# A change to a kernel

A Trainium2 kernel in raw Bass. Each change is traced through the code before it is run; then its result is given, and at the end why.

## The kernel

This version passes the check below. Parts that the changes do not touch are left out, as marked.

~~~python
from contextlib import ExitStack
import concourse.bass as bass
from concourse import mybir
F32 = mybir.dt.float32
U32 = mybir.dt.uint32
ALU = mybir.AluOpType
ACT = mybir.ActivationFunctionType
AX = mybir.AxisListType.X
P = 128
W = 128
TI = 4
NI = P // TI
IC = 4
NK = NI // IC
TC = TI * IC
CW = TC * W
IW = TI * W
XR = 4
NO = 3
HEADS = 8
E = 64
K = 8
EPS_C, EPS_O, EPS_T = 1e-6, 1e-5, 1e-5
SI = 8
NS = NI // SI
SW = SI * TI // 2 * P
HID = 512
HC = HID // P
L_LOAD, L_BNA, L_RA, L_NMU, L_U, L_TRU, L_UT, L_GRAM = 0, 6, 10, 11, 12, 14, 15, 16
S_G, S_A1, S_ATT, S_WP, S_MT = 48, 50, 51, 53, 54
L_MY, L_BNO, L_RO, L_Y, L_BETA, L_ACC = 55, 56, 57, 59, 60, 64
L_BNZ, L_STORE, L_RZ, L_ZN = 67, 67, 71, 72
L_TRZ, L_ZT, L_LOG, L_LTE = 73, 74, 75, 76
L_MAX, L_MAXI, L_EXP = 85, 87, 88
S_CAND, S_CROSS, S_TOP, S_TEXP, S_FIN = 112, 113, 114, 115, 116
S_GATH, S_POOL, STEP = 71, 73, 1
def program(nc, x, wq, bq, wk, bk, wv, wo, gamma, beta, gate_w, gate_b, w1, w2, out):
    NB = x.shape[0]
    HW = x.shape[2] * x.shape[3]
    SCALE = float(HW) ** -0.5
    LAST = NB + 3
# ... lines 42 to 45 left out
    with ExitStack() as ctx:
        def sb(name, shape, dt=F32):
            return ctx.enter_context(nc.sbuf_tensor(name, shape, dt))
        def bank(name):
            return ctx.enter_context(nc.psum_tensor(name, [P, 512], F32))
        def sem(name):
            return ctx.enter_context(nc.semaphore(name))
        U = sb("U", [P, 2, NK, CW])
        xa = sb("xa", [P, XR, CW])
        UT = sb("UT", [P, 2, IW])
        zT = sb("zT", [P, 3, IW])
        zn = sb("zn", [P, 2, IW])
        LTS = sb("LTS", [P, 2, SW])
# ... lines 59 to 76 left out
        At, WPs = Gs, A1s
        mx = sb("mx", [P, 3])
        MT = sb("MT", [P, 2, P])
        stO = sb("stO", [P, 2, 2 * TI, 3])
        sO = sb("sO", [P, 2 * TI]); rO = sb("rO", [P, 2, 2 * TI])
        stZ = sb("stZ", [P, 2, TC, 3])
        sZ = sb("sZ", [P, TC]); rZ = sb("rZ", [P, 2, TC])
        CD = sb("CD", [P, 2, 2 * NS * K + NS])
        CI = sb("CI", [P, 2, NS * K], U32)
        NM = sb("NM", [P, 2, NS])
        ci = sb("ci", [P, 3, NS * K], U32)
        soff = sb("soff", [P, NS * K])
        XV = sb("XV", [P, 2, NS * K]); XT = sb("XT", [P, 2, NS * K]); XS = sb("XS", [P, 2, NS])
        tv = sb("tv", [P, K]); tp = sb("tp", [P, K], U32); tpf = sb("tpf", [P, K]); ng = sb("ng", [P, 1])
        pos = sb("pos", [P, 2 * NS * K])
        hot = sb("hot", [P, K, 2 * NS * K])
        tok8 = sb("tok8", [P, K]); e8 = sb("e8", [P, K]); eL = sb("eL", [P, 2, NS])
        sm = sb("sm", [P, 2 + 2 * NS])
        top8 = sb("top8", [P, K])
        TV = sb("TV", [P, NB * 4])
        TK = sb("TK", [P, NB * 4])
        halves = [U[:, h, :, :].rearrange("p k n -> p (k n)") for h in range(2)]
        used = [0, 0]
        def place(h, *dims, dt=F32, parts=P):
            n = 1
            for d in dims:
                n *= d
            assert used[h] + n <= NK * CW, (h, used)
            v = halves[h][0:parts, used[h]:used[h] + n]
            used[h] += n
            if dt is not F32:
                v = v.bitcast(dt)
            if len(dims) == 2:
                return v.rearrange("p (a b) -> p a b", a=dims[0])
            if len(dims) == 3:
                return v.rearrange("p (a b c) -> p a b c", a=dims[0], b=dims[1])
            return v
        EQ = place(0, NB, 4, P)
        D = place(0, 2, 4, P)
        first = place(0, 2, 4, P)
        before = place(0, P)
        fold = place(0, E)
        FW = place(0, 2, 4, E)
        allone = place(0, P)
        wvb = place(0, 2, 4); nfirst = place(0, 2, 4)
        idx = place(0, NB, 4, dt=U32)
        idxs = place(0, NB, 4, dt=U32)
        rowf = place(0, NB, 4); boff = place(0, NB)
        stR = place(0, 2, 4, 3); vR = place(0, 2, 4); sR = place(0, 2, 4); rR = place(0, 2, 4)
        PT = place(0, E, NB)
        b1s = place(1, HID, parts=E); b2s = place(1, W, parts=E)
        b1T = place(1, HC, E); b2T = place(1, E)
        HB = place(1, 2, HC * NB); HT = place(1, 2, HC * NB)
        OT = place(1, NB, 2, E)
        V = place(1, 2, 4, W)
        CS = 4
        C = place(1, CS, 4, W)
        WR = 8
        wring = place(1, WR, 2 * HID)
        R = xa[:, :, :].rearrange("p a (b j w) -> p (a b) j w", j=4, w=W)
# ... lines 137 to 139 left out
        O = [bank(f"O{i}") for i in range(NO)]
        s_const = sem("s_const"); s_iota = sem("s_iota"); s_eps = sem("s_eps"); s_setup = sem("s_setup"); s_wtp = sem("s_wtp"); s_wtc = sem("s_wtc")
        s_x = [sem(f"s_x{i}") for i in range(XR)]
        s_acc = [sem(f"s_acc{i}") for i in range(2 * NK)]
        s_store = [sem(f"s_store{i}") for i in range(2 * NK)]
        s_setup_dve = sem("s_setup_dve")
        names = ("a_bn a_ln a_rstd a_nmu u_ready tru ut_ready gram g_copied a1 a1s att att_s "
                 "nmx pexp prs p_ready wp wps mt mt_ready my o_bn o_ln o_r scaled y gb "
                 "z_bn z_ln z_r zn trz zt_ready lg lt_done seg_v seg_i seg_nm seg_exp "
                 "tick c1 cand cross crossed t1 t2 texp fin").split()
        S = {n: sem("s_" + n) for n in names}
        s_tail = sem("s_tail"); s_prep = sem("s_prep"); s_bias = sem("s_bias")
        s_rows = [sem(f"s_rows{i}") for i in range(4)]; s_sc = [sem(f"s_sc{i}") for i in range(CS)]
        s_w = [sem(f"s_w{i}") for i in range(WR)]
        tnames = ("rowf idx diag row eq fst nf idxs rbn rvar rln rr wv cen fw pmm p_done "
                  "bt btc h hb ht o ot xt v cmm c").split()
        R_ = {n: sem("r_" + n) for n in tnames}
        def val(b):
            c, it = b
            return c if it is None else it * 2 + c
        def cnt(b, per, extra):
            c, it = b
            base = c * per + extra
            return base if it is None else it * (2 * per) + base
        def item(b, t, lag, per=1):
            c, it = b
            off, i = divmod(t - lag, NI)
            if it is None and not 0 <= c + off < NB:
                return None
            return ((c + off, it), i // per) if i % per == 0 else None
        def pair_of(b, t, lag):
            r = item(b, t, lag)
            return (r[0], r[1] // 2) if r and r[1] % 2 == 1 else None
        def late(b, t, start):
            c, it = b
            n, rest = divmod((c - NB) * NI + t - start, STEP)
            return n if it is None and rest == 0 and 0 <= n < NB else None
        def wait(eng, s, value):
            if not (isinstance(value, int) and value <= 0):
                eng.wait_ge(s, value)
        def dma_uses(b, extra=0):
            c, it = b
            base = 16 * (c // 2 + 1 + extra)
            return base if it is None else it * 16 + base
        def bodies(eng, body):
            for c in range(LAST):
                body((c, None))
        def chunk(b, k):
            return U[:, b[0] % 2, k, :]
        def utile(b, i, j):
            o = (i % IC) * IW + j * W
            return U[:, b[0] % 2, i // IC, o:o + W]
        def pair(ap, n):
            return ap[:, 2 * n * W:(2 * n + 2) * W].rearrange("p (h w) -> p w h", h=2)
        NCONST = 16 * 11
        block = ctx.enter_context(nc.Block())
        @block.sync
        def _(sp):
# ... lines 198 to 229 left out
            def weights(e, n, s, first):
                if not first:
                    sp.wait_ge(R_["o"], n - WR + 1)
                sp.dma_start(wring[:, s:s + 1, 0:HID], w1v[0:W, bass.ds(e, 1), :]).then_inc(s_w[s], 16)
                sp.dma_start(wring[:, s, HID:2 * HID].rearrange("p (a c o) -> p a c o", a=1, c=HC),
                             w2v[:, bass.ds(e, 1), :, :]).then_inc(s_w[s], 16)
            for s in range(WR):
                weights(s, s, s, True)
# ... lines 238 to 243 left out
        def _(pool):
# ... lines 245 to 251 left out
            gp.affine_select(out=ident[:, :], in_=ident[:, :], compare_op=ALU.not_equal, fill=1.0, base=0,
                             pattern=[[-1, P]], channel_multiplier=1).then_inc(s_iota, 1)
            hd = P // HEADS
            mv = mask[:, :].rearrange("p (h d) -> p h d", d=hd)
            gp.affine_select(out=mv, in_=mv, compare_op=ALU.is_ge, fill=-1e30, base=0,
                             pattern=[[-hd, HEADS], [0, hd]], channel_multiplier=1).then_inc(s_iota, 1)
            for g in range(2):
                pv = pick[:, g, :].rearrange("p (r e) -> p r e", r=2)
                gp.affine_select(out=pv, in_=pv, compare_op=ALU.not_equal, fill=1.0, base=-g * E,
                                 pattern=[[0, 2], [-1, E]], channel_multiplier=1).then_inc(s_iota, 1)
            pool.wait_ge(s_iota, 7)
            gp.affine_select(out=mv, in_=mv, compare_op=ALU.is_ge, fill=-1e30, base=hd - 1,
                             pattern=[[hd, HEADS], [0, hd]], channel_multiplier=-1).then_inc(s_iota, 1)
            for g in range(2):
                pool.wait_ge(s_iota, 8 + g)
                gp.iota(soff[g * E:(g + 1) * E, :].rearrange("p (s k) -> p s k", k=K),
                        pattern=[[SI * TI, NS], [0, K]], base=g * TI, channel_multiplier=0,
                        allow_small_or_imprecise_dtypes=True).then_inc(s_iota, 1)
            pool.wait_ge(s_iota, 10)
            gp.iota(pos[:, :], pattern=[[1, 2 * NS * K]], base=0, channel_multiplier=0,
                    allow_small_or_imprecise_dtypes=True).then_inc(s_iota, 1)
            pool.wait_ge(s_const, NCONST)
            bet_b = bet[:, :].unsqueeze(1).to_broadcast([P, TI, W])
            def rows(a, i):
                o = i % IC * IW
                return chunk(a, i // IC)[:, o:o + IW].rearrange("p (h w) -> p h w", w=W)
            def gather(n):
                if n == 0:
# ... lines 280 to 285 left out
                    gp.affine_select(out=before, in_=before, compare_op=ALU.is_gt, fill=0.0,
                                     base=0, pattern=[[-1, P]], channel_multiplier=1).then_inc(s_prep, 1)
                pool.wait_ge(R_["idx"], n + 1)
                wait(pool, R_["rbn"], n - 3)
                for j in range(4):
                    gp.indirect_dma_start(out=R[:, n, j, :], out_offset=None, in_=rows_v,
                                          in_offset=bass.IndirectOffsetOnAxis(ap=idx[:, n, j:j + 1], axis=0),
                                          ).then_inc(s_rows[n % 4], 16)
            def body(b):
                for t in range(NI):
                    if r := item(b, t, L_NMU, IC):
                        a, k = r
                        pool.wait_ge(S["a_rstd"], cnt(a, NK, k + 1))
                        wait(pool, S["u_ready"], cnt(a, NI, IC * (k - 1)))
                        gp.tensor_tensor(nA[:, k % 2, :], stA[:, k % 2, :, 1], rA[:, k % 2, :], ALU.mult).then_inc(S["a_nmu"], 1)
                        pool.wait_ge(S["a_nmu"], cnt(a, 2 * NK, 2 * k + 1))
                        gp.tensor_scalar(nA[:, k % 2, :], nA[:, k % 2, :], -1.0, None, ALU.mult).then_inc(S["a_nmu"], 1)
                    if r := item(b, t, L_BETA):
                        a, i = r
# ... lines 305 to 345 left out
        def _(act):
# ... lines 347 to 349 left out
            def body(b):
                for t in range(NI):
# ... lines 352 to 370 left out
                    if r := pair_of(b, t, L_RO):
                        a, p = r
                        act.wait_ge(S["o_bn"], cnt(a, NI, 2 * p + 2))
                        sc.activation(sO[:, :], stO[:, p % 2, :, 2], ACT.Ln, scale=1.0 / W, bias=eps[:, 1:2]).then_inc(S["o_ln"], 1)
                        act.wait_ge(S["o_ln"], cnt(a, NI // 2, p + 1))
                        wait(act, S["y"], cnt(a, NI, 2 * p - 2))
                        sc.activation(rO[:, p % 2, :], sO[:, :], ACT.Exp, scale=-0.5).then_inc(S["o_r"], 1)
                    if r := item(b, t, L_RA, IC):
                        a, k = r
                        act.wait_ge(S["a_bn"], cnt(a, NI, IC * k + IC))
                        sc.activation(sA[:, :], stA[:, k % 2, :, 2], ACT.Ln, scale=1.0 / W, bias=eps[:, 0:1]).then_inc(S["a_ln"], 1)
                        act.wait_ge(S["a_ln"], cnt(a, NK, k + 1))
                        wait(act, S["a_nmu"], cnt(a, 2 * NK, 2 * (k - 1)))
                        sc.activation(rA[:, k % 2, :], sA[:, :], ACT.Exp, scale=-0.5).then_inc(S["a_rstd"], 1)
                    if r := item(b, t, L_U):
                        a, i = r
# ... lines 387 to 395 left out
                    if r := item(b, t, L_RZ, IC):
                        a, k = r
                        act.wait_ge(S["z_bn"], cnt(a, NI, IC * k + IC))
                        sc.activation(sZ[:, :], stZ[:, k % 2, :, 2], ACT.Ln, scale=1.0 / W, bias=eps[:, 2:3]).then_inc(S["z_ln"], 1)
                        act.wait_ge(S["z_ln"], cnt(a, NK, k + 1))
                        wait(act, S["zn"], cnt(a, NI, IC * (k - 1)))
                        sc.activation(rZ[:, k % 2, :], sZ[:, :], ACT.Exp, scale=-0.5).then_inc(S["z_r"], 1)
                    if r := item(b, t, L_EXP, SI):
                        a, s = r
                        act.wait_ge(S["seg_nm"], cnt(a, NS, s + 1))
                        sc.activation(LTS[:, s % 2, :], LTS[:, s % 2, :], ACT.Exp, bias=NM[:, a[0] % 2, s:s + 1],
                                      accum_out=CD[:, a[0] % 2, 2 * NS * K + s:2 * NS * K + s + 1]).then_inc(S["seg_exp"], 1)
                    if (r := item(b, t, S_ATT, NI)):
                        a, _ = r
                        act.wait_ge(S["nmx"], cnt(a, 1, 1))
                        sc.activation(At[:, :], At[:, :], ACT.Exp, bias=mx[:, 0:1],
                                      accum_out=mx[:, 1:2]).then_inc(S["pexp"], 1)
                    if (r := item(b, t, S_TEXP, NI)):
                        a, _ = r
                        act.wait_ge(S["t1"], cnt(a, 4, 4))
                        sc.activation(e8[:, :], tv[:, :], ACT.Exp, bias=ng[:, 0:1])
                        sc.activation(eL[:, :, :], XV[:, :, 0:NS * K:K], ACT.Exp, bias=ng[:, 0:1]).then_inc(S["texp"], 1)
                    if (n := late(b, t, S_POOL)) is not None:
                        act.wait_ge(R_["rvar"], n + 1)
                        sc.activation(sR[:, n % 2, :], vR[:, n % 2, :], ACT.Ln).then_inc(R_["rln"], 1)
                        act.wait_ge(R_["rln"], n + 1)
                        sc.activation(rR[:, n % 2, :], sR[:, n % 2, :], ACT.Exp, scale=-0.5).then_inc(R_["rr"], 1)
                    if (n := late(b, t, S_POOL + 1)) is not None:
                        act.wait_ge(R_["pmm"], n + 1)
                        sc.activation(PT[:, :, n:n + 1], O[n % 2][:, 0:E].unsqueeze(2), ACT.Copy).then_inc(R_["p_done"], 1)
            bodies(act, body)
            with act.Fori(0, E // 2) as g:
                for q in range(2):
                    n = g * 2 + q
                    act.wait_ge(R_["hb"], n + 1)
                    sc.activation(HT[:, q, :], HB[:, q, :], ACT.Gelu).then_inc(R_["ht"], 1)
            for n in range(NB):
                act.wait_ge(R_["cmm"], n + 1)
                wait(act, s_sc[n % CS], n // CS * 64)
                sc.activation(C[:, n % CS, :, :].rearrange("p j w -> p (j w)"), O[n % 2][:, :], ACT.Copy).then_inc(R_["c"], 1)
        @block.tensor
        def _(pe):
# ... lines 438 to 446 left out
            def product(a, i):
                if i == 0:
                    pe.wait_ge(S["mt_ready"], cnt(a, 1, 1))
                wait(pe, S["scaled"], cnt(a, NI, i - NO + 1 if i >= NO else (-1, 0, -2)[i]))
                o = i % IC * IW
                te.matmul(O[i % NO][:, :], MT[:, a[0] % 2, :], chunk(a, i // IC)[:, o:o + IW],
                          start=True, stop=True).then_inc(S["my"], 1)
            def body(b):
                for t in range(NI):
# ... lines 456 to 483 left out
                        for j in range(TI):
                            v = UT[:, i % 2, j * W:(j + 1) * W]
                            last = te.matmul(G[:, 0:P], v, v, start=(i == 0 and j == 0), stop=(i == NI - 1 and j == TI - 1))
                        last.then_inc(S["gram"], 1)
                    if (r := item(b, t, S_CROSS, NI)):
                        a, _ = r
                        pe.wait_ge(S["cand"], cnt(a, 1, 1))
                        pe.wait_ge(S["seg_exp"], cnt(a, NS, NS))
                        c, it = a
                        pe.wait_ge(S["mt_ready"], cnt(a, 1, 2 if it is not None else min(2, NB - c)))
                        n = 2 * NS * K + NS
                        for g in range(2):
                            last = te.matmul(MB[:, g * n:(g + 1) * n], pick[:, g, :], CD[:, a[0] % 2, :], start=True, stop=True)
                        last.then_inc(S["cross"], 1)
                    if (r := item(b, t, S_A1, NI)):
                        a, _ = r
                        pe.wait_ge(S["g_copied"], cnt(a, 1, 1))
                        wait(pe, S["crossed"], cnt(a, 1, -1))
                        wait(pe, S["mt_ready"], cnt(a, 1, 0))
                        te.matmul(MB[:, 0:P], Gs[:, :], wT[:, 1, :], start=True, stop=True).then_inc(S["a1"], 1)
# ... lines 504 to 508 left out
                    if (r := item(b, t, S_WP, NI)):
                        a, _ = r
                        pe.wait_ge(S["p_ready"], cnt(a, 1, 1))
                        te.matmul(MB[:, 0:P], At[:, :], wT[:, 2, :], start=True, stop=True).then_inc(S["wp"], 1)
                    if (r := item(b, t, S_MT, NI)):
                        a, _ = r
                        pe.wait_ge(S["wps"], cnt(a, 1, 1))
                        te.matmul(MB[:, 0:P], wvn[:, :], WPs[:, :], start=True, stop=True).then_inc(S["mt"], 1)
                    if (n := late(b, t, S_POOL)) is not None:
                        pe.wait_ge(R_["diag"], n + 1)
                        wait(pe, R_["eq"], n - 1)
                        te.matmul((G, O[2])[n % 2][:, :], allone, D[:, n % 2, :, :].rearrange("p j w -> p (j w)"),
                                  start=True, stop=True).then_inc(R_["row"], 1)
                    if (n := late(b, t, S_POOL + 1)) is not None:
                        pe.wait_ge(R_["fw"], n + 1)
                        wait(pe, R_["p_done"], n - 1)
                        for j in range(4):
                            last = te.matmul(O[n % 2][:, 0:E], R[:, n, j, :], FW[:, n % 2, j, :], start=(j == 0), stop=(j == 3))
# ... lines 527 to 535 left out
            def hidden(n, s, uses):
                pe.wait_ge(s_w[s], uses)
                for c in range(HC):
                    last = te.matmul((G, O[2])[s % 2][:, c * NB:(c + 1) * NB], wring[:, s, c * P:(c + 1) * P],
                                     PT[:, bass.ds(n, 1), :], start=True, stop=True)
                last.then_inc(R_["h"], 1)
            def output(n, s):
                pe.wait_ge(R_["ht"], n + 1)
                wait(pe, R_["ot"], n - 1)
                for c in range(HC):
                    last = te.matmul((T0, T1)[s % 2][:, 0:NB], wring[:, s, HID + c * P:HID + (c + 1) * P],
                                     HT[:, s % 2, c * NB:(c + 1) * NB], start=(c == 0), stop=(c == HC - 1))
                last.then_inc(R_["o"], 1)
# ... lines 549 to 558 left out
            def turn(n):
                te.transpose((T0, T1)[n % 2][:, 0:P], OT[:, n, :, :].rearrange("p g e -> p (g e)"), ident[:, :]).then_inc(R_["xt"], 1)
# ... lines 561 to 571 left out
        def _(dve):
# ... lines 573 to 575 left out
            def link(ins):
                chain[0] += 1
                ins.then_inc(s_setup_dve, 1)
                dve.wait_ge(s_setup_dve, chain[0])
# ... lines 580 to 588 left out
            def body(b):
                for t in range(NI):
# ... lines 591 to 594 left out
                    if r := item(b, t, L_BNO):
# ... lines 596 to 603 left out
                        ve.tensor_tensor(chunk(a, i // IC)[:, o:o + IW].rearrange("p (h w) -> p h w", w=W),
                                         O[i % NO][:, :].rearrange("p (h w) -> p h w", w=W),
                                         gam[:, :].unsqueeze(1).to_broadcast([P, TI, W]), ALU.mult).then_inc(S["scaled"], 1)
                    if (r := item(b, t, S_TOP, NI)):
                        a, _ = r
                        dve.wait_ge(S["cross"], cnt(a, 1, 1))
                        n = 2 * NS * K + NS
                        mv = MB[:, 0:2 * n].rearrange("p (g n) -> p g n", g=2)
                        ve.tensor_copy(XV[:, :, :], mv[:, :, 0:NS * K])
                        ve.tensor_copy(XT[:, :, :], mv[:, :, NS * K:2 * NS * K])
                        ve.tensor_copy(XS[:, :, :], mv[:, :, 2 * NS * K:n]).then_inc(S["crossed"], 1)
                        dve.wait_ge(S["crossed"], cnt(a, 1, 1))
                        xv = XV[:, :, :].rearrange("p g n -> p (g n)")
                        dve.sem_inc(S["tick"], 1)
                        ve.max(tv[:, :], xv).then_inc(S["t1"], 1)
                        dve.wait_ge(S["t1"], cnt(a, 4, 1))
                        ve.tensor_scalar(ng[:, :], tv[:, 0:1], -1.0, None, ALU.mult)
                        dve.sem_inc(S["tick"], 1)
                        ve.max_index(tp[:, :], tv[:, :], xv).then_inc(S["t1"], 1)
                        dve.wait_ge(S["t1"], cnt(a, 4, 2))
                        ve.tensor_copy(tpf[:, :], tp[:, :]).then_inc(S["t1"], 1)
                        dve.wait_ge(S["t1"], cnt(a, 4, 3))
                        M = 2 * NS * K
                        ve.tensor_tensor(hot[:, :, :], pos[:, :].unsqueeze(1).to_broadcast([P, K, M]),
                                         tpf[:, :].unsqueeze(2).to_broadcast([P, K, M]), ALU.is_equal).then_inc(S["t1"], 1)
                    if (r := item(b, t, S_A1, NI)):
                        a, _ = r
                        dve.wait_ge(S["a1"], cnt(a, 1, 1))
                        ve.tensor_copy(A1s[:, :], MB[:, 0:P]).then_inc(S["a1s"], 1)
                    if (r := item(b, t, S_ATT, NI)):
                        a, _ = r
                        dve.wait_ge(S["att"], cnt(a, 1, 1))
                        ve.scalar_tensor_tensor(At[:, :], MB[:, 0:P], SCALE, mask[:, :], ALU.mult, ALU.add).then_inc(S["att_s"], 1)
                        dve.wait_ge(S["att_s"], cnt(a, 1, 1))
                        ve.tensor_reduce(mx[:, 0:1], At[:, :], AX, ALU.max, negate=True).then_inc(S["nmx"], 1)
                    if (r := item(b, t, S_ATT + 1, NI)):
                        a, _ = r
                        dve.wait_ge(S["pexp"], cnt(a, 1, 1))
                        ve.reciprocal(mx[:, 2:3], mx[:, 1:2]).then_inc(S["prs"], 1)
                        dve.wait_ge(S["prs"], cnt(a, 1, 1))
                        ve.tensor_scalar(At[:, :], At[:, :], mx[:, 2:3], None, ALU.mult).then_inc(S["p_ready"], 1)
                    if (r := item(b, t, S_WP, NI)):
                        a, _ = r
                        dve.wait_ge(S["wp"], cnt(a, 1, 1))
                        ve.tensor_copy(WPs[:, :], MB[:, 0:P]).then_inc(S["wps"], 1)
                    if (r := item(b, t, S_MT, NI)):
                        a, _ = r
                        dve.wait_ge(S["mt"], cnt(a, 1, 1))
                        ve.tensor_copy(MT[:, a[0] % 2, :], MB[:, 0:P]).then_inc(S["mt_ready"], 1)
                    if r := item(b, t, L_BNA):
                        a, i = r
                        k = i // IC
                        if i % IC == 0:
                            c, it = a
                            base = 16 * (2 * c + k // XR + 1)
                            dve.wait_ge(s_x[k % XR], base if it is None else it * 64 + base)
                            wait(dve, S["a_nmu"], cnt(a, 2 * NK, 2 * (k - 1)))
                        for n in range(TI // 2):
# ... lines 662 to 674 left out
                    if r := item(b, t, L_MAX, SI):
                        a, s = r
                        q = a[0] % 2
                        dve.wait_ge(S["lt_done"], cnt(a, NI // 2, (SI * s + SI) // 2))
                        if s == 0:
                            wait(dve, S["cross"], cnt(a, 1, -1))
                        dve.sem_inc(S["tick"], 1)
                        ve.max(CD[:, q, s * K:(s + 1) * K], LTS[:, s % 2, :]).then_inc(S["seg_v"], 1)
                    if (r := item(b, t, L_MAXI, SI)):
                        a, s = r
                        q = a[0] % 2
                        dve.wait_ge(S["seg_v"], cnt(a, NS, s + 1))
                        dve.sem_inc(S["tick"], 1)
                        ve.max_index(CI[:, q, s * K:(s + 1) * K], CD[:, q, s * K:(s + 1) * K], LTS[:, s % 2, :]).then_inc(S["seg_i"], 1)
                        ve.tensor_scalar(NM[:, q, s:s + 1], CD[:, q, s * K:s * K + 1], -1.0, None, ALU.mult).then_inc(S["seg_nm"], 1)
                    if (r := item(b, t, S_CAND, NI)):
                        a, _ = r
                        q = a[0] % 2
                        dve.wait_ge(S["seg_i"], cnt(a, NS, NS))
                        ve.tensor_scalar(ci[:, 0, :], CI[:, q, :], P - 1, 7, ALU.bitwise_and, ALU.logical_shift_left)
                        ve.tensor_scalar(ci[:, 1, :], CI[:, q, :], 7, None, ALU.logical_shift_right)
                        ve.tensor_scalar(ci[:, 2, :], CI[:, q, :], 9, 2, ALU.logical_shift_right, ALU.logical_shift_left).then_inc(S["c1"], 1)
                        dve.wait_ge(S["c1"], cnt(a, 3, 1))
                        tk = CD[:, q, NS * K:2 * NS * K]
                        ve.tensor_tensor(tk, ci[:, 0, :], ci[:, 1, :], ALU.add).then_inc(S["c1"], 1)
                        dve.wait_ge(S["c1"], cnt(a, 3, 2))
                        ve.tensor_tensor(tk, tk, ci[:, 2, :], ALU.add).then_inc(S["c1"], 1)
                        dve.wait_ge(S["c1"], cnt(a, 3, 3))
                        ve.tensor_tensor(tk, tk, soff[:, :], ALU.add).then_inc(S["cand"], 1)
                    if (r := item(b, t, S_TOP + 1, NI)):
                        a, _ = r
                        M = 2 * NS * K
                        dve.wait_ge(S["t1"], cnt(a, 4, 4))
                        xt = XT[:, :, :].rearrange("p g n -> p (g n)").unsqueeze(1).to_broadcast([P, K, M])
                        ve.tensor_tensor(hot[:, :, :], hot[:, :, :], xt, ALU.mult).then_inc(S["t2"], 1)
                        dve.wait_ge(S["t2"], cnt(a, 5, 1))
                        ve.tensor_reduce(tok8[:, :], hot[:, :, :], AX, ALU.add).then_inc(S["t2"], 1)
                    if (r := item(b, t, S_FIN, NI)):
                        a, _ = r
                        dve.wait_ge(S["texp"], cnt(a, 1, 1))
                        ve.tensor_tensor(sm[:, 2:2 + 2 * NS], eL[:, :, :].rearrange("p g n -> p (g n)"),
                                         XS[:, :, :].rearrange("p g n -> p (g n)"), ALU.mult).then_inc(S["t2"], 1)
                        dve.wait_ge(S["t2"], cnt(a, 5, 3))
                        ve.tensor_reduce(sm[:, 0:1], sm[:, 2:2 + 2 * NS], AX, ALU.add).then_inc(S["t2"], 1)
                        dve.wait_ge(S["t2"], cnt(a, 5, 4))
                        ve.reciprocal(sm[:, 1:2], sm[:, 0:1]).then_inc(S["t2"], 1)
                        dve.wait_ge(S["t2"], cnt(a, 5, 5))
                        bv = val(a)
                        for g in range(2):
                            h = slice(g * E, (g + 1) * E)
                            ve.tensor_scalar(TV[h, bass.ds(bv * 4, 4)], e8[h, g * 4:g * 4 + 4], sm[h, 1:2], None, ALU.mult)
                            last = ve.tensor_copy(TK[h, bass.ds(bv * 4, 4)], tok8[h, g * 4:g * 4 + 4])
                        last.then_inc(S["fin"], 1)
                    if (n := late(b, t, S_GATH)) is not None:
                        if n == 0:
                            dve.wait_ge(s_prep, 4)
                            ve.tensor_tensor(fold, ident[:, 0:E], ident[:, E:2 * E], ALU.add)
                        dve.wait_ge(S["fin"], n + 1)
                        ve.tensor_scalar(rowf[:, n, :], TK[:, n * 4:n * 4 + 4], boff[:, n:n + 1], None, ALU.add).then_inc(R_["rowf"], 1)
                        dve.wait_ge(R_["rowf"], n + 1)
                        ve.tensor_copy(idx[:, n, :], rowf[:, n, :]).then_inc(R_["idx"], 1)
                    if (n := late(b, t, S_POOL)) is not None:
                        q = n % 2
                        ve.tensor_tensor(D[:, q, :, :], ident[:, :].unsqueeze(1).to_broadcast([P, 4, P]),
                                         TK[:, n * 4:n * 4 + 4].unsqueeze(2).to_broadcast([P, 4, P]), ALU.mult).then_inc(R_["diag"], 1)
                        dve.wait_ge(s_rows[n % 4], n // 4 * 64 + 64)
                        for m in range(2):
                            last = ve.bn_stats(stR[:, q, 2 * m:2 * m + 2, :].rearrange("p n s -> p (n s)"),
                                               R[:, n, 2 * m:2 * m + 2, :].rearrange("p h w -> p w h"))
                        last.then_inc(R_["rbn"], 1)
                        dve.wait_ge(R_["rbn"], n + 1)
                        ve.tensor_scalar(vR[:, q, :], stR[:, q, :, 2], 1.0 / W, EPS_T, ALU.mult, ALU.add).then_inc(R_["rvar"], 1)
                        ve.tensor_tensor(R[:, n, :, :], R[:, n, :, :], stR[:, q, :, 1].unsqueeze(2).to_broadcast([P, 4, W]),
                                         ALU.subtract).then_inc(R_["cen"], 1)
                        dve.wait_ge(R_["rr"], n + 1)
                        ve.tensor_tensor(wvb[:, q, :], TV[:, n * 4:n * 4 + 4], rR[:, q, :], ALU.mult).then_inc(R_["wv"], 1)
                        dve.wait_ge(R_["wv"], n + 1)
                        wait(dve, R_["pmm"], n - 1)
                        ve.tensor_tensor(FW[:, q, :, :], fold.unsqueeze(1).to_broadcast([P, 4, E]),
                                         wvb[:, q, :].unsqueeze(2).to_broadcast([P, 4, E]), ALU.mult).then_inc(R_["fw"], 1)
                    if (n := late(b, t, S_POOL + 1)) is not None:
                        q = n % 2
                        dve.wait_ge(R_["row"], n + 1)
                        ve.tensor_tensor(EQ[:, n, :, :], (G, O[2])[n % 2][:, :].rearrange("p (j w) -> p j w", j=4),
                                         TK[:, n * 4:n * 4 + 4].unsqueeze(2).to_broadcast([P, 4, P]), ALU.is_equal).then_inc(R_["eq"], 1)
                        dve.wait_ge(R_["eq"], n + 1)
                        ve.tensor_tensor(first[:, q, :, :], EQ[:, n, :, :], before.unsqueeze(1).to_broadcast([P, 4, P]),
                                         ALU.mult).then_inc(R_["fst"], 1)
                        dve.wait_ge(R_["fst"], n + 1)
                        ve.tensor_reduce(nfirst[:, q, :], first[:, q, :, :], AX, ALU.add).then_inc(R_["nf"], 1)
                        dve.wait_ge(R_["nf"], 2 * n + 1)
                        ve.tensor_scalar(nfirst[:, q, :], nfirst[:, q, :], 0.5, float(1 << 20), ALU.is_gt, ALU.mult).then_inc(R_["nf"], 1)
                        dve.wait_ge(R_["nf"], 2 * n + 2)
                        ve.tensor_tensor(idxs[:, n, :], nfirst[:, q, :], rowf[:, n, :], ALU.add).then_inc(R_["idxs"], 1)
            bodies(dve, body)
            dve.wait_ge(R_["bt"], 1)
# ... lines 771 to 773 left out
            def hidden(n, s):
                dve.wait_ge(R_["h"], n + 1)
                ve.tensor_tensor(HB[:, s % 2, :].rearrange("p (c b) -> p c b", b=NB),
                                 (G, O[2])[s % 2][:, 0:HC * NB].rearrange("p (c b) -> p c b", b=NB),
                                 b1T[:, :, bass.ds(n, 1)].to_broadcast([P, HC, NB]), ALU.add).then_inc(R_["hb"], 1)
            def output(n, s):
                dve.wait_ge(R_["o"], n + 1)
                ve.tensor_tensor(OT[:, :, :, bass.ds(n, 1)],
                                 (T0, T1)[s % 2][:, 0:NB].unsqueeze(2).unsqueeze(3).to_broadcast([P, NB, 2, 1]),
                                 b2T[:, bass.ds(n, 1)].unsqueeze(2).unsqueeze(3).to_broadcast([P, NB, 2, 1]), ALU.add).then_inc(R_["ot"], 1)
            hidden(0, 0)
            hidden(1, 1)
# ... lines 786 to 796 left out
_INS = ["x", "L0_conv_wq", "L0_conv_bq", "L0_conv_wk", "L0_conv_bk", "L0_conv_wv", "L0_conv_wo", "L0_conv_gamma",
        "L0_conv_beta", "L0_ffn_gate_w", "L0_ffn_gate_b", "L0_ffn_weight1", "L0_ffn_weight2"]
def kernel(**inputs):
# ... lines 800 to 804 left out
    for name in _INS:
        a = np.ascontiguousarray(inputs[name])
        arrays[f"in_{name}"] = a
        args.append(nc.dram_tensor(f"in_{name}", a.shape, F32, kind="ExternalInput").ap())
    shape = inputs["x"].shape
    args.append(nc.dram_tensor("out_dram", shape, F32, kind="ExternalOutput").ap())
# ... lines 811 to 814 left out
~~~

## The check

Each version is built for the chip and then run in the instruction-level simulator with its race detector on. The run must end, and the outputs must be finite and agree with the reference within bounds. A version can fail by a data race, a semaphore race, a deadlock, NaN or inf, wrong values, a read of memory that it has not written, or a refusal by the build. The simulator fills memory that was never written with NaN and refuses most reads of bytes that still belong to an earlier tile.

## Change 1, to the kernel above

~~~diff
--- before.py
+++ after.py
@@ -32,7 +32,7 @@
 L_BNZ, L_STORE, L_RZ, L_ZN = 67, 67, 71, 72
 L_TRZ, L_ZT, L_LOG, L_LTE = 73, 74, 75, 76
 L_MAX, L_MAXI, L_EXP = 85, 87, 88
-S_CAND, S_CROSS, S_TOP, S_TEXP, S_FIN = 112, 113, 114, 115, 116
+S_CROSS, S_TOP, S_TEXP, S_FIN = 113, 114, 115, 116
 S_GATH, S_POOL, STEP = 71, 73, 1
 def program(nc, x, wq, bq, wk, bk, wv, wo, gamma, beta, gate_w, gate_b, w1, w2, out):
     NB = x.shape[0]
@@ -84,9 +84,9 @@
         CD = sb("CD", [P, 2, 2 * NS * K + NS])
         CI = sb("CI", [P, 2, NS * K], U32)
         NM = sb("NM", [P, 2, NS])
-        ci = sb("ci", [P, 3, NS * K], U32)
+        cu = sb("cu", [P, 5, NB * 4], U32)
         soff = sb("soff", [P, NS * K])
-        XV = sb("XV", [P, 2, NS * K]); XT = sb("XT", [P, 2, NS * K]); XS = sb("XS", [P, 2, NS])
+        XV = sb("XV", [P, 2, NS * K]); XS = sb("XS", [P, 2, NS])
         tv = sb("tv", [P, K]); tp = sb("tp", [P, K], U32); tpf = sb("tpf", [P, K]); ng = sb("ng", [P, 1])
         pos = sb("pos", [P, 2 * NS * K])
         hot = sb("hot", [P, K, 2 * NS * K])
@@ -94,7 +94,7 @@
         sm = sb("sm", [P, 2 + 2 * NS])
         top8 = sb("top8", [P, K])
         TV = sb("TV", [P, NB * 4])
-        TK = sb("TK", [P, NB * 4])
+        TK = sb("TK", [P, NB * 4]); tokf = sb("tokf", [P, NB * 4])
         halves = [U[:, h, :, :].rearrange("p k n -> p (k n)") for h in range(2)]
         used = [0, 0]
         def place(h, *dims, dt=F32, parts=P):
@@ -146,12 +146,12 @@
         names = ("a_bn a_ln a_rstd a_nmu u_ready tru ut_ready gram g_copied a1 a1s att att_s "
                  "nmx pexp prs p_ready wp wps mt mt_ready my o_bn o_ln o_r scaled y gb "
                  "z_bn z_ln z_r zn trz zt_ready lg lt_done seg_v seg_i seg_nm seg_exp "
-                 "tick c1 cand cross crossed t1 t2 texp fin").split()
+                 "tick cand cross crossed xv t0 t1 t2 texp rsum tk tv").split()
         S = {n: sem("s_" + n) for n in names}
         s_tail = sem("s_tail"); s_prep = sem("s_prep"); s_bias = sem("s_bias")
         s_rows = [sem(f"s_rows{i}") for i in range(4)]; s_sc = [sem(f"s_sc{i}") for i in range(CS)]
         s_w = [sem(f"s_w{i}") for i in range(WR)]
-        tnames = ("rowf idx diag row eq fst nf idxs rbn rvar rln rr wv cen fw pmm p_done "
+        tnames = ("code rowf idx diag row eq fst nf idxs rbn rvar rln rr wv cen fw pmm p_done "
                   "bt btc h hb ht o ot xt v cmm c").split()
         R_ = {n: sem("r_" + n) for n in tnames}
         def val(b):
@@ -265,7 +265,7 @@
             for g in range(2):
                 pool.wait_ge(s_iota, 8 + g)
                 gp.iota(soff[g * E:(g + 1) * E, :].rearrange("p (s k) -> p s k", k=K),
-                        pattern=[[SI * TI, NS], [0, K]], base=g * TI, channel_multiplier=0,
+                        pattern=[[SW, NS], [0, K]], base=g * NS * SW, channel_multiplier=0,
                         allow_small_or_imprecise_dtypes=True).then_inc(s_iota, 1)
             pool.wait_ge(s_iota, 10)
             gp.iota(pos[:, :], pattern=[[1, 2 * NS * K]], base=0, channel_multiplier=0,
@@ -405,16 +405,32 @@
                         act.wait_ge(S["seg_nm"], cnt(a, NS, s + 1))
                         sc.activation(LTS[:, s % 2, :], LTS[:, s % 2, :], ACT.Exp, bias=NM[:, a[0] % 2, s:s + 1],
                                       accum_out=CD[:, a[0] % 2, 2 * NS * K + s:2 * NS * K + s + 1]).then_inc(S["seg_exp"], 1)
+                        act.wait_ge(S["seg_i"], cnt(a, NS, s + 1))
+                        q = a[0] % 2
+                        sc.activation(CD[:, q, (NS + s) * K:(NS + s + 1) * K], CI[:, q, s * K:(s + 1) * K], ACT.Identity,
+                                      bias=soff[:, s * K:s * K + 1]).then_inc(S["cand"], 1)
                     if (r := item(b, t, S_ATT, NI)):
                         a, _ = r
                         act.wait_ge(S["nmx"], cnt(a, 1, 1))
                         sc.activation(At[:, :], At[:, :], ACT.Exp, bias=mx[:, 0:1],
                                       accum_out=mx[:, 1:2]).then_inc(S["pexp"], 1)
+                    if (r := item(b, t, S_ATT + 1, NI)):
+                        a, _ = r
+                        act.wait_ge(S["prs"], cnt(a, 1, 1))
+                        sc.activation(At[:, :], At[:, :], ACT.Identity, scale=mx[:, 2:3]).then_inc(S["p_ready"], 1)
                     if (r := item(b, t, S_TEXP, NI)):
                         a, _ = r
-                        act.wait_ge(S["t1"], cnt(a, 4, 4))
+                        act.wait_ge(S["t1"], cnt(a, 1, 1))
                         sc.activation(e8[:, :], tv[:, :], ACT.Exp, bias=ng[:, 0:1])
                         sc.activation(eL[:, :, :], XV[:, :, 0:NS * K:K], ACT.Exp, bias=ng[:, 0:1]).then_inc(S["texp"], 1)
+                    if (r := item(b, t, S_FIN, NI)):
+                        a, _ = r
+                        act.wait_ge(S["rsum"], cnt(a, 1, 1))
+                        for g in range(2):
+                            h = slice(g * E, (g + 1) * E)
+                            last = sc.activation(TV[h, val(a) * 4:val(a) * 4 + 4], e8[h, g * 4:g * 4 + 4], ACT.Identity,
+                                                 scale=sm[h, 1:2])
+                        last.then_inc(S["tv"], 1)
                     if (n := late(b, t, S_POOL)) is not None:
                         act.wait_ge(R_["rvar"], n + 1)
                         sc.activation(sR[:, n % 2, :], vR[:, n % 2, :], ACT.Ln).then_inc(R_["rln"], 1)
@@ -487,7 +503,7 @@
                         last.then_inc(S["gram"], 1)
                     if (r := item(b, t, S_CROSS, NI)):
                         a, _ = r
-                        pe.wait_ge(S["cand"], cnt(a, 1, 1))
+                        pe.wait_ge(S["cand"], cnt(a, NS, NS))
                         pe.wait_ge(S["seg_exp"], cnt(a, NS, NS))
                         c, it = a
                         pe.wait_ge(S["mt_ready"], cnt(a, 1, 2 if it is not None else min(2, NB - c)))
@@ -609,23 +625,25 @@
                         dve.wait_ge(S["cross"], cnt(a, 1, 1))
                         n = 2 * NS * K + NS
                         mv = MB[:, 0:2 * n].rearrange("p (g n) -> p g n", g=2)
-                        ve.tensor_copy(XV[:, :, :], mv[:, :, 0:NS * K])
-                        ve.tensor_copy(XT[:, :, :], mv[:, :, NS * K:2 * NS * K])
-                        ve.tensor_copy(XS[:, :, :], mv[:, :, 2 * NS * K:n]).then_inc(S["crossed"], 1)
-                        dve.wait_ge(S["crossed"], cnt(a, 1, 1))
+                        ve.tensor_copy(XV[:, :, :], mv[:, :, 0:NS * K]).then_inc(S["xv"], 1)
+                        ve.tensor_copy(XS[:, :, :], mv[:, :, 2 * NS * K:n])
                         xv = XV[:, :, :].rearrange("p g n -> p (g n)")
+                        dve.wait_ge(S["xv"], cnt(a, 1, 1))
                         dve.sem_inc(S["tick"], 1)
-                        ve.max(tv[:, :], xv).then_inc(S["t1"], 1)
-                        dve.wait_ge(S["t1"], cnt(a, 4, 1))
-                        ve.tensor_scalar(ng[:, :], tv[:, 0:1], -1.0, None, ALU.mult)
+                        ve.max(tv[:, :], xv).then_inc(S["t0"], 1)
+                        dve.wait_ge(S["t0"], cnt(a, 3, 1))
+                        ve.tensor_scalar(ng[:, :], tv[:, 0:1], -1.0, None, ALU.mult).then_inc(S["t1"], 1)
                         dve.sem_inc(S["tick"], 1)
-                        ve.max_index(tp[:, :], tv[:, :], xv).then_inc(S["t1"], 1)
-                        dve.wait_ge(S["t1"], cnt(a, 4, 2))
-                        ve.tensor_copy(tpf[:, :], tp[:, :]).then_inc(S["t1"], 1)
-                        dve.wait_ge(S["t1"], cnt(a, 4, 3))
-                        M = 2 * NS * K
-                        ve.tensor_tensor(hot[:, :, :], pos[:, :].unsqueeze(1).to_broadcast([P, K, M]),
-                                         tpf[:, :].unsqueeze(2).to_broadcast([P, K, M]), ALU.is_equal).then_inc(S["t1"], 1)
+                        ve.max_index(tp[:, :], tv[:, :], xv).then_inc(S["t0"], 1)
+                        dve.wait_ge(S["t0"], cnt(a, 3, 2))
+                        ve.tensor_copy(tpf[:, :], tp[:, :]).then_inc(S["t0"], 1)
+                        dve.wait_ge(S["t0"], cnt(a, 3, 3))
+                        xt = mv[:, :, NS * K:2 * NS * K]
+                        for k in range(K):
+                            last = ve.scalar_tensor_tensor(hot[:, k, :].rearrange("p (g n) -> p g n", g=2),
+                                                           pos[:, :].rearrange("p (g n) -> p g n", g=2), tpf[:, k:k + 1], xt,
+                                                           ALU.is_equal, ALU.mult, accum_out=tok8[:, k:k + 1])
+                        last.then_inc(S["crossed"], 1)
                     if (r := item(b, t, S_A1, NI)):
                         a, _ = r
                         dve.wait_ge(S["a1"], cnt(a, 1, 1))
@@ -640,8 +658,6 @@
                         a, _ = r
                         dve.wait_ge(S["pexp"], cnt(a, 1, 1))
                         ve.reciprocal(mx[:, 2:3], mx[:, 1:2]).then_inc(S["prs"], 1)
-                        dve.wait_ge(S["prs"], cnt(a, 1, 1))
-                        ve.tensor_scalar(At[:, :], At[:, :], mx[:, 2:3], None, ALU.mult).then_inc(S["p_ready"], 1)
                     if (r := item(b, t, S_WP, NI)):
                         a, _ = r
                         dve.wait_ge(S["wp"], cnt(a, 1, 1))
@@ -687,50 +703,42 @@
                         dve.sem_inc(S["tick"], 1)
                         ve.max_index(CI[:, q, s * K:(s + 1) * K], CD[:, q, s * K:(s + 1) * K], LTS[:, s % 2, :]).then_inc(S["seg_i"], 1)
                         ve.tensor_scalar(NM[:, q, s:s + 1], CD[:, q, s * K:s * K + 1], -1.0, None, ALU.mult).then_inc(S["seg_nm"], 1)
-                    if (r := item(b, t, S_CAND, NI)):
-                        a, _ = r
-                        q = a[0] % 2
-                        dve.wait_ge(S["seg_i"], cnt(a, NS, NS))
-                        ve.tensor_scalar(ci[:, 0, :], CI[:, q, :], P - 1, 7, ALU.bitwise_and, ALU.logical_shift_left)
-                        ve.tensor_scalar(ci[:, 1, :], CI[:, q, :], 7, None, ALU.logical_shift_right)
-                        ve.tensor_scalar(ci[:, 2, :], CI[:, q, :], 9, 2, ALU.logical_shift_right, ALU.logical_shift_left).then_inc(S["c1"], 1)
-                        dve.wait_ge(S["c1"], cnt(a, 3, 1))
-                        tk = CD[:, q, NS * K:2 * NS * K]
-                        ve.tensor_tensor(tk, ci[:, 0, :], ci[:, 1, :], ALU.add).then_inc(S["c1"], 1)
-                        dve.wait_ge(S["c1"], cnt(a, 3, 2))
-                        ve.tensor_tensor(tk, tk, ci[:, 2, :], ALU.add).then_inc(S["c1"], 1)
-                        dve.wait_ge(S["c1"], cnt(a, 3, 3))
-                        ve.tensor_tensor(tk, tk, soff[:, :], ALU.add).then_inc(S["cand"], 1)
-                    if (r := item(b, t, S_TOP + 1, NI)):
-                        a, _ = r
-                        M = 2 * NS * K
-                        dve.wait_ge(S["t1"], cnt(a, 4, 4))
-                        xt = XT[:, :, :].rearrange("p g n -> p (g n)").unsqueeze(1).to_broadcast([P, K, M])
-                        ve.tensor_tensor(hot[:, :, :], hot[:, :, :], xt, ALU.mult).then_inc(S["t2"], 1)
-                        dve.wait_ge(S["t2"], cnt(a, 5, 1))
-                        ve.tensor_reduce(tok8[:, :], hot[:, :, :], AX, ALU.add).then_inc(S["t2"], 1)
                     if (r := item(b, t, S_FIN, NI)):
                         a, _ = r
                         dve.wait_ge(S["texp"], cnt(a, 1, 1))
                         ve.tensor_tensor(sm[:, 2:2 + 2 * NS], eL[:, :, :].rearrange("p g n -> p (g n)"),
                                          XS[:, :, :].rearrange("p g n -> p (g n)"), ALU.mult).then_inc(S["t2"], 1)
-                        dve.wait_ge(S["t2"], cnt(a, 5, 3))
+                        dve.wait_ge(S["t2"], cnt(a, 2, 1))
                         ve.tensor_reduce(sm[:, 0:1], sm[:, 2:2 + 2 * NS], AX, ALU.add).then_inc(S["t2"], 1)
-                        dve.wait_ge(S["t2"], cnt(a, 5, 4))
-                        ve.reciprocal(sm[:, 1:2], sm[:, 0:1]).then_inc(S["t2"], 1)
-                        dve.wait_ge(S["t2"], cnt(a, 5, 5))
+                        dve.wait_ge(S["t2"], cnt(a, 2, 2))
+                        ve.reciprocal(sm[:, 1:2], sm[:, 0:1]).then_inc(S["rsum"], 1)
                         bv = val(a)
                         for g in range(2):
                             h = slice(g * E, (g + 1) * E)
-                            ve.tensor_scalar(TV[h, bass.ds(bv * 4, 4)], e8[h, g * 4:g * 4 + 4], sm[h, 1:2], None, ALU.mult)
                             last = ve.tensor_copy(TK[h, bass.ds(bv * 4, 4)], tok8[h, g * 4:g * 4 + 4])
-                        last.then_inc(S["fin"], 1)
+                        last.then_inc(S["tk"], 1)
                     if (n := late(b, t, S_GATH)) is not None:
                         if n == 0:
                             dve.wait_ge(s_prep, 4)
                             ve.tensor_tensor(fold, ident[:, 0:E], ident[:, E:2 * E], ALU.add)
-                        dve.wait_ge(S["fin"], n + 1)
-                        ve.tensor_scalar(rowf[:, n, :], TK[:, n * 4:n * 4 + 4], boff[:, n:n + 1], None, ALU.add).then_inc(R_["rowf"], 1)
+                        if n in (0, NB - 1):
+                            m = NB - 1 if n == 0 else NB
+                            dve.wait_ge(S["tk"], m)
+                            f = slice(4 * n, 4 * m)
+                            base = 0 if n == 0 else 4
+                            ve.tensor_copy(cu[:, 0, f], TK[:, f]).then_inc(R_["code"], 1)
+                            dve.wait_ge(R_["code"], base + 1)
+                            ve.tensor_scalar(cu[:, 1, f], cu[:, 0, f], P - 1, 7, ALU.bitwise_and, ALU.logical_shift_left)
+                            ve.tensor_scalar(cu[:, 2, f], cu[:, 0, f], 6, 15 * 8, ALU.logical_shift_right, ALU.bitwise_and)
+                            ve.tensor_scalar(cu[:, 3, f], cu[:, 0, f], 11, 4, ALU.logical_shift_right, ALU.bitwise_and)
+                            ve.tensor_scalar(cu[:, 4, f], cu[:, 0, f], 7, 3, ALU.logical_shift_right, ALU.bitwise_and).then_inc(R_["code"], 1)
+                            dve.wait_ge(R_["code"], base + 2)
+                            ve.tensor_tensor(cu[:, 1, f], cu[:, 1, f], cu[:, 2, f], ALU.add)
+                            ve.tensor_tensor(cu[:, 3, f], cu[:, 3, f], cu[:, 4, f], ALU.add).then_inc(R_["code"], 1)
+                            dve.wait_ge(R_["code"], base + 3)
+                            ve.tensor_tensor(tokf[:, f], cu[:, 1, f], cu[:, 3, f], ALU.add).then_inc(R_["code"], 1)
+                            dve.wait_ge(R_["code"], base + 4)
+                        ve.tensor_scalar(rowf[:, n, :], tokf[:, n * 4:n * 4 + 4], boff[:, n:n + 1], None, ALU.add).then_inc(R_["rowf"], 1)
                         dve.wait_ge(R_["rowf"], n + 1)
                         ve.tensor_copy(idx[:, n, :], rowf[:, n, :]).then_inc(R_["idx"], 1)
                     if (n := late(b, t, S_POOL)) is not None:
@@ -747,6 +755,7 @@
                         ve.tensor_tensor(R[:, n, :, :], R[:, n, :, :], stR[:, q, :, 1].unsqueeze(2).to_broadcast([P, 4, W]),
                                          ALU.subtract).then_inc(R_["cen"], 1)
                         dve.wait_ge(R_["rr"], n + 1)
+                        dve.wait_ge(S["tv"], n + 1)
                         ve.tensor_tensor(wvb[:, q, :], TV[:, n * 4:n * 4 + 4], rR[:, q, :], ALU.mult).then_inc(R_["wv"], 1)
                         dve.wait_ge(R_["wv"], n + 1)
                         wait(dve, R_["pmm"], n - 1)
~~~

### Trace

1. Hunks in order.
 - `S_CAND` is dropped.
 - Tensors: `ci` and `XT` go; `cu [P,5,NB*4]` U32 and `tokf` come.
 - Semaphores: `c1` and `fin` go; `xv t0 rsum tk tv` and `R_["code"]` come.
 - Pool: `soff` gets step `SW` and base `g*NS*SW`.
 - ACT: it gains the `CD` candidate write (`cand`), the `At` scaling (`p_ready`) and the `TV` write (`tv`). `S_TEXP` waits `t1` at 1 per item.
 - PE: the cross waits `cand` at `NS` per item.
 - DVE: `S_TOP` reads `MB` directly in eight `scalar_tensor_tensor`. The cand, `S_TOP + 1` and `At` blocks go. `S_FIN` is recounted, `S_GATH` decodes codes, and `S_POOL` waits `tv`.

2. Constants: NI=32, NK=8, NS=4, SW=2048, and n = 2·32+4 = 68, so two groups take 136 columns of `MB`, inside one bank. `mv[:, :, 32:64]` is [P,2,32]. `pos` has 64 columns and rearranges to the same shape.

3. Is the new code decoded to the same token? The old token was (x&127)<<7 + (x>>7) + ((x>>9)<<2) + 32s + 4g, with x below 2048. With r = x>>7 the row is (r&3) + 8(r>>2) + 32s + 4g. The new code is x + 2048s + 8192g: bits 0-6 column, 7-8 r&3, 9-10 r>>2, 11-12 s, 13 g. `6, 15*8` sends bits 9-12 to 3-6, giving 8(r>>2)+32s. `11, 4` sends bit 13 to bit 2, giving 4g. `7, 3` gives r&3. `P - 1, 7` gives the column part. For x=1500, s=3, g=1 the code is 15836: the old form gives 92·128+11+8+96+4 = 11895. The new form gives 11776 + ((247)&120=112) + ((7)&4=4) + (123&3=3) = 11895. They agree, and the largest code, 16383, is exact in fp32.

4. Does `TK`, now holding codes, break its readers? `D` and `EQ` only compare entries, and the mapping is one to one, so duplicates are the same ones. `rowf` needs tokens and reads `tokf`.

5. Is `tokf` written before each `rowf`? At n=0, m=NB-1, so columns 0..4(NB-1) are decoded after `tk` reaches NB-1. At n=NB-1 the last four columns follow with base 4. Increments of `code` are copy 1, fourth shift 2, second add 3, final add 4, then 5 to 8; the waits are base+1..base+4. DVE issues `tk` itself: item NB-2 at time 32(NB-2)+116, which is 32·NB+52, before n=0 at 32·NB+71. Item NB-1 comes at +84 and n=NB-1 at 70+NB; the removed wait on `fin` at n+1 had exactly that need at that spot, so the final wait is no stricter. Closed.

6. `soff` was read by DVE and is now read by ACT as bias. The Pool increments are 7, 8, then 9 and 10 for the two halves, and Pool executes `wait_ge(s_iota, 10)` before it can raise `a_nmu`. ACT waits on `a_nmu` in the `L_RA` block long before `L_EXP`. The chain holds. Column `s*K` is constant over k, so one column serves eight candidates.

7. ACT writes `CD[:, q, (4+s)*8 ...]`. Could PE still be reading that half for item a-2? `L_MAX` with s=0 waits `cross` to a, so crosses through a-1 are complete, and ACT follows through `seg_nm` and `seg_i`. Could DVE overwrite `CI[q]` for a+2 while ACT reads it? Its `L_MAX` waited for cross a+1, that followed cross a, and cross a waited for `cand` at 4(a+1). Ordered. The fourth ACT write comes at time 112, the cross at 113, so no cycle arises. A uint32 input to an fp32 engine is converted; the Trainium skill does not say that ACTIVATE forbids it. Identity needs no dedicated set, being a cheap function the skill's "ScalarE: Activation LUTs" counts as filler in every set.

8. `MB` is held longer: the eight reads end before `crossed`. The next PE writer is a1, item c-1 in body c at t=18; it waits `crossed` to c-2, which is the increment of item c-3 in the same body. DVE runs `S_TOP` ahead of `S_A1`, so no circle. At the tail, a1 is absent for item NB. Does cross(NB-1) then wait for the reads of NB-2? `mt_ready` does not cover it, because it was met in body NB. `cand` at 4·NB needs `seg_i` of segment 3 at time 32a+111, issued by DVE behind `S_TOP` of a-1 at 32a+82. DVE is a strict FIFO by the skill's PSUM page, and a completed later instruction with its semaphore stands behind the earlier reads. Closed for every a.

9. `S_TOP` chain: `t0` gets max, max_index and the `tpf` copy, waits 1, 2, 3 of three. `XV` is waited through `xv`. `XS` has no increment of its own, but the later waited `t0` lies behind it. `t1` follows `ng`, after the wait that proves `tv`; ACT reads tensor `tv`, `ng` and `XV` then. `tok8` is read in `S_FIN` after `t2` waits issued behind it. The skill's VectorE page warns that a stale same-engine read needs a semaphore between; waits on `t0` 3 for `tpf` and `t2` for `tok8` supply it. The operands are one PSUM tensor, one SBUF tensor and a pointer scalar, so the limit of one PSUM input holds. Unselected entries multiply to zero, so the sum is the code.

10. `t2` now gets two increments, waited at 1 and 2 of two; `rsum` one. ACT reads `sm[h,1:2]` and its own `e8` after `rsum`, which DVE raised after `texp`; both are proved. Next item's DVE write of `sm` waits a later `texp`, behind the ACT reads in FIFO. `TV` is read after `tv` at n+1. At +84 DVE may have waited `rr` only for n up to 10, and ACT reaches `S_FIN` before its own `late` block of that tick, so neither blocks the other.

11. `At` scaling: ACT waits `prs`, which DVE raised after `pexp`, so its own Exp is complete. `p_ready` rises once per item, as PE expects. `mx[:, 2:3]` is rewritten only after a later `pexp`. The writer of `Gs` is in left-out lines; PE's `wp` read precedes the last step of the next gram on PE.

12. Removed names: no printed line still uses `c1`, `fin`, `XT` or `ci`; left-out lines cannot be checked. The semaphores counted come to about 143, against the 256 on the core, of which some are reserved. Growth at NB=16 would be 1280+256-384-256 = 896 bytes per partition; the total cannot be formed because lines 59 to 76 are left out.

13. Nothing open was found. The riskiest access is the direct read of `MB` through `xt` at the tail, closed by `pe.wait_ge(S["cand"], cnt(a, NS, NS))` through `seg_i`. Remaining doubt lies in ACTIVATE on U32 input, the accumulator form and the space total. The forecast is that the version passes.

Verdict before the run: it passes the check (chance of passing: 82 in 100).

### Result

The version passed the check.

## Why change 1 passed

A near version deadlocked:

~~~text
DeadlockException: Deadlock detected!
simulate(): machine quiescent with 29 timeline(s) still parked — deadlock:
  core 0 I-16365: parked on SemWait { wait: SyncWait { sync_type: semaphore, id: 224, ant_name: Some("r_rvar"), wait_mode: sem_ge_imm, wait_value: Some(11), wait_reg: None }, receive_overhead_ns: 8 }
  core 0 I-27587: parked on SemWait { wait: SyncWait { sync_type: semaphore, id: 217, ant_name: Some("r_diag"), wait_mode: sem_ge_imm, wait_value: Some(11), wait_reg: None }, receive_overhead_ns: 12 }
[cut]
~~~

From that version to this one:

~~~diff
--- before.py
+++ after.py
@@ -722,6 +722,6 @@
                             dve.wait_ge(s_prep, 4)
                             ve.tensor_tensor(fold, ident[:, 0:E], ident[:, E:2 * E], ALU.add)
-                        if n in (0, NB - 4):
-                            m = NB - 4 if n == 0 else NB
+                        if n in (0, NB - 1):
+                            m = NB - 1 if n == 0 else NB
                             dve.wait_ge(S["tk"], m)
                             f = slice(4 * n, 4 * m)
~~~

The easiest place to break is the batched decode in the `S_GATH` block, because `dve.wait_ge(S["tk"], m)` waits on DVE for increments that DVE itself makes in its `S_FIN` block. The deciding rule comes from the code: an in-order engine can only wait for its own increments if they were issued earlier in its stream.

The last item's `tk` is issued at 32(NB-1)+116 = 32·NB+84. The gather for n runs at 32·NB+71+n. Under `if n in (0, NB - 1)` the full wait comes at 32·NB+70+NB, which is +86 for NB = 16, after +84. The first wait, for NB-1, needs item NB-2, whose `tk` is issued at +52, before +71.

The near version waited for all NB at n = NB-4. With NB = 16 that is n = 12 at +83, one tick before `S_FIN` of the last item, so DVE parks for ever. The message fits: `S_POOL` for n = 10 also falls at +83, after the gather block in DVE's stream. Its `diag` and `rvar` increments never come, so the waits on `r_diag` and `r_rvar` stay parked at 11. NB = 16 is inferred from this fit; the shape is not printed. The DVE wait on `tk` is likely among the cut entries.

The trace in hindsight. The forecast was right. Step 5 decided it: it placed the last `tk` at +84 and the second decode at `70+NB`, and saw that DVE issues `tk` itself. It left NB unset there, so the margin of two ticks at NB = 16 was not stated.

Step 7 misread one count. `L_MAX` with s=0 waits `cross` at `cnt(a, 1, -1)`, which is a-1, not a, so only the crosses through item a-2 are proved complete. That is still the item whose `CD` half is reused, so the conclusion stands. 

The pass settles for the build and simulator the doubts of step 13: ACTIVATE on U32 input, the accumulator form and the space total. How a chip treats them is not run. Steps 11 and 12 rested partly on left-out lines, for the writer of `Gs` and the removed names.

To carry over. When per-item waits are batched into one wait on an engine's own later increments, compute the tick of the last increment and the tick of the wait with the real item count, and check the block order where they share a tick.
